# A change to a kernel

A Trainium2 kernel in raw Bass. Each change is traced through the code before it is run; then its result is given, and at the end why.

## The inputs

From the reference program:

~~~python
kernel_name = 'mk_adaln_d1_jaxref_r4_bd6188'
_drawn_inputs = setup_inputs
def setup_inputs(seed: int=0):
    np.random.seed(seed)
    _w = jnp.asarray
    def _L0_attn_setup():
        import jax, jax.numpy as jnp
        import numpy as np
        D_MODEL = 256
        N_HEADS = 16
        SEQ_LEN = 512
        BATCH = 4
        D_HEAD = D_MODEL // N_HEADS
        key = jax.random.key(seed)
        ks = jax.random.split(key, 5)
        s = 1.0 / np.sqrt(D_MODEL)
        x = jax.random.normal(ks[0], (BATCH, SEQ_LEN, D_MODEL), dtype=jnp.float32)
        W_qkv = jax.random.uniform(ks[1], (3 * D_MODEL, D_MODEL), jnp.float32, -s, s)
        b_qkv = jax.random.uniform(ks[2], (3 * D_MODEL,), jnp.float32, -s, s)
        W_o = jax.random.uniform(ks[3], (D_MODEL, D_MODEL), jnp.float32, -s, s)
        b_o = jax.random.uniform(ks[4], (D_MODEL,), jnp.float32, -s, s)
        return {'x': x, 'W_qkv': W_qkv, 'b_qkv': b_qkv, 'W_o': W_o, 'b_o': b_o}
    _L0_attn_in = _L0_attn_setup()
    def _L0_ffn_setup():
        import jax, jax.numpy as jnp
        import numpy as np
        D_MODEL, D_FF, N_EXPERTS, TOP_K = (256, 512, 8, 2)
        B, S = (2, 512)
        key = jax.random.key(seed)
        k1, k2, k3, k4 = jax.random.split(key, 4)
        scale = 0.02
        return {'x': jax.random.normal(k1, (B, S, D_MODEL), dtype=jnp.float32), 'gate_w': jax.random.normal(k2, (D_MODEL, N_EXPERTS), dtype=jnp.float32) * scale, 'w1': jax.random.normal(k3, (N_EXPERTS, D_MODEL, D_FF), dtype=jnp.float32) * scale, 'w2': jax.random.normal(k4, (N_EXPERTS, D_FF, D_MODEL), dtype=jnp.float32) * scale}
    _L0_ffn_in = _L0_ffn_setup()
    _L0_c = _w((lambda *s: np.random.randn(*s).astype(np.float32) * 0.05)(4, 256))
    _L0_wmod = _w((lambda *s: np.random.randn(*s).astype(np.float32) * 0.05)(256, 6 * 256) * 256 ** (-0.5))
    _d = {'L0_attn_x': _L0_attn_in['x'], 'L0_attn_W_qkv': _L0_attn_in['W_qkv'], 'L0_attn_b_qkv': _L0_attn_in['b_qkv'], 'L0_attn_W_o': _L0_attn_in['W_o'], 'L0_attn_b_o': _L0_attn_in['b_o'], 'L0_ffn_gate_w': _L0_ffn_in['gate_w'], 'L0_ffn_w1': _L0_ffn_in['w1'], 'L0_ffn_w2': _L0_ffn_in['w2'], 'L0_c': _L0_c, 'L0_wmod': _L0_wmod}
    _x0 = _d['L0_attn_x']
    _d['L0_attn_x'] = jax.random.normal(jax.random.fold_in(jax.random.key(seed), 1), (4, 1024, 256), dtype=_x0.dtype)
    del _x0
    return _d
def setup_inputs(seed=0):
    import zlib
    import numpy as np
    out = dict(_drawn_inputs(seed))
    spreads = {}
    factors = {'L0_attn_W_qkv': 7.467,
     'L0_attn_b_qkv': 8.0,
     'L0_attn_W_o': 5.903,
     'L0_attn_b_o': 21.513,
     'L0_ffn_gate_w': 4.912,
     'L0_ffn_w1': 4.274,
     'L0_ffn_w2': 4.233,
     'L0_c': 3.062,
     'L0_wmod': 3.011}
    for name, (base, spread) in spreads.items():
        noise = np.random.default_rng([zlib.crc32(name.encode()), seed]).standard_normal(out[name].shape)
        drawn = base * np.exp(spread * noise) if base else spread * noise
        out[name] = jnp.asarray(drawn.astype(out[name].dtype))
    for name, factor in factors.items():
        out[name] = (out[name] * factor).astype(out[name].dtype)
    return out
~~~

## The kernel

This version passes the check below. Parts that the changes do not touch are left out, as marked.

~~~python
from contextlib import ExitStack
import concourse.bass as bass
from concourse import mybir
F32 = mybir.dt.float32
FR = mybir.dt.float32r
BF16 = mybir.dt.bfloat16
I32 = mybir.dt.int32
U32 = mybir.dt.uint32
ACT = mybir.ActivationFunctionType
ALU = mybir.AluOpType
AX = mybir.AxisListType
B, T, D, H = 4, 1024, 256, 16
NT = T // 128
E, FF = 8, 512
NG = 4 * B
NEG = -1.0e30
EPS = 1e-5
NW = 24
LAG = 3
WARM = 16
SLOTS = 5
SEGS = ((0, 3), (3, 4))
NF = (B * T * 2 + E * 127) // 128
NA = -(-((B - 1) * T * 2 - E * 127) // 128)
NL = (B - 1) * T * 2 // 128 + E
PAIRS = (6, 16)
RANGE = ((0, NL), (NA, NF))
EMPTY = 128 * (NF - NA)
def maxima_of(tiles):
    blocks = []
    for h in range(4):
        for q in tiles:
            blocks += [(h, q, 0, 4, False), (h, q, 4, q + 1, True)] if q >= 4 else [(h, q, 0, q + 1, True)]
    return blocks
MAXES_0 = maxima_of(range(4)) + maxima_of(range(4, 8))
MAXES_G = maxima_of(range(8))
NM0 = len(maxima_of(range(4)))
NM = len(MAXES_G)
LEAD = 34
CROW = 1.5
AHEAD = (18, 7)
SCORES = [(f, j, p) for f in range(2) for j in range(4 * f + 4) for p in range(2)]
def maxima(g):
    return MAXES_G if g else MAXES_0
def ahead(g, f):
    return 0 if g else AHEAD[f]
ROWS = [(which, n, part) for which, parts in enumerate(((0, 0, 0, 1, 1, 2), (0, 1, 2, 0, 1, 0)))
        for part in range(3) for n in range(6) if parts[n] == part]
def slot_of(g):
    return (g - (NG - 3)) % 3
def is_cut(n):
    f, j, _ = SCORES[n]
    return j >= 4 * f
def schedule():
    order, at, now = [], {}, [0]
    def run(parts):
        for n, (delay, step) in enumerate(parts):
            if delay and n:
                at.setdefault(now[0] + delay, []).insert(0, [(0, step)] + parts[n + 1:])
                return
            order.append(step)
    def place(w, k, parts):
        at.setdefault(NW * w + k, []).append(parts)
    def stats(b):
        return ([(min(n, 1), ("stat", b, n)) for n in range(NT)]
                + [(0.5, ("rstd", 1, b, n, 2)) for n in range(16)])
    def stats0(half):
        return ([(0, ("stat", 0, 4 * half + n)) for n in range(4)]
                + [(0, ("rstd", 1, 0, n, half)) for n in range(16)])
    def ln2(b, wait=3, pace=1, rest=0.5, n4=4):
        parts, d = [(0, ("x2", b))], 0
        for n in range(NT):
            parts.append((d, ("stat2", b, n)))
            d = 1 if n % pace == pace - 1 else 0
        parts += [(d if n == 0 else rest if n % (n4 if pace > 1 else 1) == 0 else 0, ("rstd", 2, b, n, 2)) for n in range(16)]
        return parts + [(1 if tp else wait, ("h2", b, tp)) for tp in range(4)] + [(1, ("h2st", b))]
    def recip(u, wait=11):
        return [(0, ("lsum", u)), (wait, ("recip", u)), (1, ("lrec", u)), (1, ("lrep", u))]
    def logits(b, tp, rest=0.5):
        return [(0, ("lgt", b, tp)), (1, ("lg", b, tp)), (rest, ("top", b, tp, 0)), (rest, ("top", b, tp, 1))]
    def route(s, rest, many=1):
        return [(0 if n % many else rest, ("route", s, n)) for n in range(NR)]
    def table(s, at, rest, late):
        steps, places = seg_tiles(s) * 2 // PAIRS[s], []
        for c in range(steps):
            places.append((at + 4 * rest * c, [(rest if n else 0, ("hot", s, c, n)) for n in range(4)]))
            places.append((at + 4 * rest * c + 3 * rest + late, [(0, ("tok", s, c))]))
        places.append((at + 4 * rest * steps + late, [(rest, ("table", s, n)) for n in range(5)]))
        return places
    def combine(n):
        return [(0, ("comb", n)), (0.5, ("out_st", n))]
    def one(*step):
        return [(0, step)]
    nw = NW
    for half in range(2):
        place(-3, 0, stats0(half) + [(0, ("mod",))] * (half == 0))
    for half in range(2):
# ... lines 98 to 124 left out
        if u < 2 * B - 1:
            place(2 * u + 2, 7, [(0, ("lsum", u)), (4, ("recip", u)), (1, ("lrec", u)), (2, ("lrep", u))])
            place(2 * u + 2, 17, one("div", u))
    place(0, 18, one("mod2"))
    place(0, 20, one("gates"))
    place(0, 22, one("bvo"))
    for b in range(B - 1):
        for tp, k in enumerate((20, 22, 23, 25)):
            place(4 * b + 4, k, one("out", b, tp))
# ... lines 134 to 142 left out
    for k, parts in table(0, 6, 0.5, 2):
# ... lines 144 to 199 left out
    at = {}
    def place(k, parts):
        at.setdefault(k, []).append(parts)
    place(0, recip(2 * B - 1, 1))
# ... lines 204 to 210 left out
    for k, parts in table(1, 26, 1, 1):
# ... lines 212 to 243 left out
def seg_tiles(s):
    return (SEGS[s][1] - SEGS[s][0]) * NT
ROUTE = ((5, 1, 3, 3, 2, 4, 2, 4, 4, 4, 5), (5, 1, 4, 4, 4, 5, 2, 4, 4, 5, 6))
NR = len(ROUTE[0])
LATE = ()
RING = 10
def gat_ring(n):
    return n % RING if n < 3 * NT else RING + n - 3 * NT
SIGNALS = {
    "warm": {},
    "mod": {"px": 1, "mod": 2},
    "mod2": {"px": 1, "mod2": 6},
    "gates": {"px": 1, "gt": 1, "gd": 16, "gb": 16 * B},
    "stat": {"stat": 2},
    "stat2": {"stat": 2},
# ... lines 259 to 263 left out
    "qk_hi": {"hi": 1, "sub_d": lambda u, *_: int(u == 0), "sub_p": lambda u, *_: int(u > 0)},
    "qk_lo": {"mid": 1, "sub_d": lambda u, *_: int(u == 0), "sub_p": lambda u, *_: int(u > 0)},
    "sd": {"sd0": 32, "sd1": 32, "sd2": 32},
    "rep": {"rep_a": lambda g, half: 192 * (half == 0),
            **{f"rep{i}": (lambda g, half, i=i: (208 if g >= 3 else 192) * (slot_of(g) == i and half > 0)) for i in range(3)}},
    "max": {"m": 1, "mx": 1},
    "cmax": {"cp": 1},
    "crow": {"px": 1, "ct": 1, "cd": 16, "crow_a": lambda g, f: 16 * (f == 0), "crow": lambda g, f: 16 * (f > 0)},
# ... lines 272 to 308 left out
FIRST = {"c0": 16, "gbb": 16 * B, "wm0": 16, "wm1": 16, "ld_xa": 16, "ld_x0": 16, "ld_x1": 16, "ld_x2": 16, "ld_x3": 16, "ld_w": 16, "ld_bq": 16, "ld_o": 48, "ld_gw": 16,
         "ld_io": 32, "const": 13, "tok0": 1, "cu0": 6, "neg": 3, "neg_p": 4, "cs": 1, "po0": 1}
PX_READER = {"mod": ("mod", 1), "mod2": ("mod2", 1), "gates": ("gt", 1), "tr": ("hT", 1), "v": ("v", 1), "qk": ("sf", 1),
             "crow": ("ct", 1), "bvo": ("bvo", 1), "out": ("oa", 1), "lgt": ("h2t", 1), "lg": ("lg", 1), "route": ("route", 1), "tok": ("tok", 1)}
EARLY = {("tr", 0, 0, 0): 0, ("tr", 0, 1, 0): 1, ("qk", 0, 0, 0): 3, ("qk", 0, 1, 0): 4, ("tr", 0, 0, 1): 2, ("tr", 0, 1, 1): 5,
         ("qk", 0, 0, 1): 6, ("qk", 0, 1, 1): 0, ("v", 0, 0): 3, ("v", 0, 1): 4, ("v", 0, 2): 6, ("v", 0, 3): 6}
XN_LAST = {"tr": "px", "gates": "gd", "out": "om", "lg": "px"}
class Signal:
    def __init__(self, sem):
        self.sem, self.n, self.before, self.after = sem, 0, {}, {}
class Lane:
    def __init__(self, eng):
        self.eng, self.seen = eng, {}
    def wait_ge(self, sig, value):
        if value > self.seen.get(sig, 0):
            self.eng.wait_ge(sig.sem, value)
            self.seen[sig] = value
def adaln_block(nc, x, wqkvT, b_qk, b_v, woT, b_o, gate_w, w1, w2, cT, wmod, iota, out):
    ctx = ExitStack()
    def sb(name, shape, dt=F32, c=None):
        return (c or ctx).enter_context(nc.sbuf_tensor(name, shape, dt))
    def ps(name, shape, c=None):
        return (c or ctx).enter_context(nc.psum_tensor(name, shape, F32))
    with ctx:
        ident = sb("ident", [128, 128])
        identb = sb("identb", [128, 128], BF16)
        MT = sb("MT", [128, 128], BF16)
        XB = sb("XB", [128, NT, D])
        G3 = sb("G3", [128, B, 3, D])
        SBB, CBB, GA = [G3[:, :, i, :] for i in range(3)]
        MOD = sb("MOD", [128, 12, B])
        MS = sb("MS", [128, 4, B])
        LG = sb("LG", [128, B * NT, E])
        V8 = sb("V8", [128, B * NT, 8])
        I8 = sb("I8", [128, B * NT, 8], U32)
        IF = sb("IF", [128, B * NT, 2])
        TW = sb("TW", [128, 2, B * NT])
        OH = sb("OH", [128, 2, B * NT, E], BF16)
        OM = sb("OM", [128, B * NT, E], BF16)
        CC = sb("CC", [128, 25, E])
        TI = sb("TI", [128, E], I32)
        TF = sb("TF", [128, 4, E])
        CU = [sb(f"CU{i}", [128, 4 + E]) for i in range(6)]
        RM = sb("RM", [128, E])
        DI = sb("DI", [128, B * NT * 2], I32)
        DF = sb("DF", [128, 2, B * NT * 2])
        TK = sb("TK", [128, 2, NF])
        TM1 = sb("TM1", [128, 2, NF])
        DU = sb("DU", [128, NF - NA])
        TMI = sb("TMI", [128, NF], I32)
        TOK = sb("TOK", [128, NF], U32)
        ROW = sb("ROW", [128, NF], U32)
        TQ = sb("TQ", [1, 2, NF])
        TE = sb("TE", [1, NF], I32)
        IO = sb("IO", [128, 128])
        PI = sb("PI", [128, 1])
        LOW = sb("LOW", [128, 128], BF16)
        ONE = sb("ONE", [128, 128], BF16)
        XN = sb("XN", [128, 4, D])
        H2 = XN[:, 0:2, :].rearrange("p a (k n) -> p (a k) n", k=2)
        BNS = sb("BNS", [128, 2, 6])
        MV = sb("MV", [128, B * NT, 2])
        RS = sb("RS", [128, B * NT])
        RT = sb("RT", [128, B * NT])
        VE = sb("VE", [128, B * NT])
        GW = sb("GW", [128, 2, E])
        att = ExitStack()
        XA = sb("XA", [128, (B - 1) * NT, D], F32, att)
        hT = sb("hT", [128, 2, T], F32, att)
        W = sb("W", [128, 2, 768], F32, att)
        SF = sb("SF", [128, 2, 512], F32, att)
        V = [sb("V0", [128, NT, H, 17], F32, att)]
        SP = sb("SP", [128, 3, 2, T], BF16, att)
        ZR = sb("ZR", [3, T], BF16, att)
        QK = sb("QK", [128, 3, 4, 2, T], BF16, att)
        PR = sb("PR", [128, SLOTS, 2, 512], F32, att)
        V.append(sb("V1", [128, NT, H, 17], F32, att))
        OS = sb("OS", [128, 2, T], F32, att)
        JK = sb("JK", [128, 2, 512], BF16, att)
        MK = sb("MK", [128, 512], BF16, att)
        MXA = sb("MXA", [128, 2, 4, 8], F32, att)
        MXF = sb("MXF", [128, 2, 4, 4], F32, att)
        CR = sb("CR", [128, 4, 8], F32, att)
        CP = sb("CP", [128, 3, 4, 8], BF16, att)
        CPH = sb("CPH", [128, 2, 3, 4, 4], BF16, att)
        CT = sb("CT", [96, 2, 128], BF16, att)
        BO = sb("BO", [128, D], F32, att)
        OP = sb("OP", [128, 2, T], F32, att)
        LP = sb("LP", [128, T], F32, att)
        LC = LP[:, 0:64]
        BVB = LP[:, 0:256].rearrange("p (c n) -> p c n", c=2)
        WO = sb("WO", [128, 2, D], F32, att)
        BQ = sb("BQ", [128, 4], F32, att)
        BV = sb("BV", [128, 2], F32, att)
        CS = sb("CS", [128, 2, B], F32, att)
        TM = sb("TM", [128, 2, D], F32, att)
        GBO = TM[:, 0, :]
        WM0 = LP[:, :].rearrange("p (k n) -> p k n", k=2)
        WM1 = OP
# ... lines 408 to 410 left out
        HOTS = [[sb("OLO0", [128, 2, PAIRS[0], 128], BF16, hot), sb("OHI0", [128, 2, PAIRS[0], NL], BF16, hot),
# ... lines 412 to 418 left out
        XT = sb("XT", [128, 2, 2, 2, 128], FR, ffn)
        HS = sb("HS", [128, 2, FF], F32, ffn)
        HT = sb("HT", [128, 2, 2, 4, 128], FR, ffn)
        YO = sb("YO", [128, 4, D], F32, ffn)
        sb("PAD1", [128, D], F32, ffn)
        XL = sb("XL", [128, 3, D], F32, ffn)
        GB = sb("GB", [128, B, D], F32, ffn)
        end = ExitStack()
        YG = [sb(f"YG{i}", [128, 2, D], F32, end) for i in range(4)]
        XR = [sb(f"XR{i}", [128, D], F32, end) for i in range(4)]
# ... lines 429 to 436 left out
        last = ExitStack()
# ... lines 438 to 440 left out
        PX = ps("PX", [128, 512])
        pat = ExitStack()
        PS = [ps(f"PS{i}", [128, 512], pat) for i in range(3)]
        PM = [ps(f"PM{i}", [128, 512], pat) for i in range(3)]
        PO = ps("PO", [128, 512], pat)
        pat.close()
        pff = ExitStack()
        PHT = [ps(f"PHT{i}", [128, 4, 128], pff) for i in range(2)]
        PY = [ps("PY0", [128, 512], pff)]
        PXT = ps("PXT", [128, 4, 128], pff)
        PH = [ps(f"PH{i}", [128, 512], pff) for i in range(2)]
        PY.append(ps("PY1", [128, 512], pff))
        pff.close()
        CD = nc.dram_tensor("CD", [NG, 96, 128], BF16).ap()
        CDH = nc.dram_tensor("CDH", [2, 48, 128], BF16).ap()
        SD = nc.dram_tensor("SD", [2 * B, 3, 2, 128, T], BF16).ap()
        LD = nc.dram_tensor("LD", [2 * B, 8, T], F32).ap()
        GD = nc.dram_tensor("GD", [32, 128], F32).ap()
        X2 = nc.dram_tensor("X2", [B, T, D], F32).ap()
        H2D = nc.dram_tensor("H2D", [B * T, D], F32).ap()
        LOWS, HIGHS = (W1L, W2L), (W1H, W2H)
        YT = nc.dram_tensor("YT", [EMPTY + B * T * 2, D], F32).ap()
        LR = nc.dram_tensor("LR", [2 * B, 8, T], F32).ap()
        order = schedule()
        names = dict.fromkeys(n for by in (FIRST, *SIGNALS.values()) for n in by)
        S = {n: Signal(ctx.enter_context(nc.semaphore(f"s_{n}"))) for n in names}
# ... lines 467 to 469 left out
        for step in order:
            kind, *a = step
            for n, add in SIGNALS[kind].items():
                S[n].before[step] = S[n].n
                S[n].n += add if isinstance(add, int) else add(*a)
                S[n].after[step] = S[n].n
            if kind in PX_READER and (kind != "route" or a[1] == 1):
                px_before[step] = px_seen.get(EARLY.get(step, 6))
                px_seen[EARLY.get(step, 6)] = step
            if kind in ("norm", "gates", "lgt") or kind == "out" and a[1] % 2 == 0:
# ... lines 480 to 489 left out
        def after(name, *step):
            return S[name], S[name].after[step]
        def px_free(lane, step):
            if px_before[step] is not None:
                name, add = PX_READER[px_before[step][0]]
                lane.wait_ge(S[name], S[name].before[px_before[step]] + add)
        def xn_free(lane, step):
            if xn_before[step] is not None:
                name = XN_LAST[xn_before[step][0]]
                lane.wait_ge(*after(name, *xn_before[step]))
        def bank(step):
            return (*PM, *PS, PX)[EARLY.get(step, 6)]
        def bank_free(lane, i):
            name, add = PX_READER[px_seen[i][0]]
            lane.wait_ge(S[name], S[name].before[px_seen[i]] + add)
        def sub_done(lane, key, stage):
            lane.wait_ge(*after("sub_d" if key[0] == 0 else "sub_p", stage, *key))
        def sd_done(lane, u, part, half=2):
            lane.wait_ge(*after(f"sd{part}", "sd", u, half if u else min(half, 1)))
        def xt(n0, n1):
            return XA[:, n0:n1, :] if n0 < (B - 1) * NT else XB[:, n0 - (B - 1) * NT:n1 - (B - 1) * NT, :]
        def x2_tiles(b):
            return X2[b].rearrange("(t p) d -> p t d", p=128)
        def store_wait(lane, tiles):
            for t in range(tiles - 4, tiles):
                lane.wait_ge(*after(f"ys{t % 4}", "ystore", t))
        def od_wait(lane, g):
            lane.wait_ge(*after(f"od{g % 2}", "od", g))
        def sync_program(eng):
            sp = Lane(eng)
            wm = wmod.rearrange("(k p) n -> p k n", p=128)
            for half, name in enumerate(("ld_xa", "ld_x0")):
                eng.dma_start(xt(4 * half, 4 * half + 4),
                              x[0, 512 * half:512 * half + 512].rearrange("(t p) d -> p t d", p=128)).then_inc(S[name].sem, 16)
            eng.dma_start(BQ[:, :], b_qk).then_inc(S["ld_bq"].sem, 16)
            eng.dma_start(BV[:, :], b_v).then_inc(S["ld_o"].sem, 16)
            eng.dma_start(BO[:, :], b_o.partition_broadcast(128)).then_inc(S["ld_o"].sem, 16)
            eng.dma_start(WO[:, :, :], woT.rearrange("(k p) n -> p k n", p=128)).then_inc(S["ld_o"].sem, 16)
            eng.dma_start(WM1[:, :, :], wm[:, :, 512:1536]).then_inc(S["wm1"].sem, 16)
            for b in range(1, B):
                eng.dma_start(xt(b * NT, (b + 1) * NT),
# ... lines 531 to 534 left out
            for step in order:
                kind, *a = step
                if kind == "gates":
                    sp.wait_ge(*after("gt", "gates"))
                    eng.dma_start(GD, XN[0:32, 0, 0:128]).then_inc(S["gd"].sem, 16)
                    sp.wait_ge(*after("gd", "gates"))
                    for b in range(B):
                        eng.dma_start(G3[:, b, :, :].rearrange("p t (k n) -> p t k n", k=2),
                                      GD.rearrange("(t k b) n -> b t k n", k=2, b=B)[b, 0:3].partition_broadcast(128)
                                      ).then_inc(S["gb"].sem, 16)
                elif kind == "rep":
# ... lines 546 to 550 left out
                    if g == 1:
                        sp.wait_ge(*after(f"rep{slot_of(0)}", "rep", 0, 1))
                    if g >= 3:
                        sp.wait_ge(S["neg"], 3)
                        eng.dma_start(QK[96:99, r, :, 0, :], ZR[:, :].unsqueeze(1).broadcast_to([3, 4, T])
                                      ).then_inc(S[f"rep{r}"].sem, 16)
                    for which, n, part in ROWS:
                        sd_done(sp, u, part, half)
                        eng.dma_start(QK[16 * n:16 * n + 16, r, :, which, sl],
                                      SD[u, part, which, r0:r0 + 64, sl].rearrange("(h r) t -> r h t", r=16)
                                      ).then_inc(S["rep_a" if half == 0 else f"rep{r}"].sem, 16)
                elif kind == "sd":
                    u, half = a
                    for part in range(3):
                        for which in range(2):
# ... lines 566 to 570 left out
                            sl = slice(512 * (half == 1), T - 512 * (half == 0))
                            eng.dma_start(SD[u, part, which, :, sl], SP[:, part, which, sl]).then_inc(S[f"sd{part}"].sem, 16)
                elif kind == "crow":
                    g, f = a
                    sp.wait_ge(*after("ct", "crow", g, f))
                    n, cd = (96, CD[g]) if f == 2 else (48, CDH[f])
                    eng.dma_start(cd, CT[0:n, g % 2 if g else f, :]).then_inc(S["cd"].sem, 16)
                    sp.wait_ge(*after("cd", "crow", g, f))
                    eng.dma_start(QK[96:99, slot_of(g), :, 0, 512 * (f == 1):T - 512 * (f == 0)],
                                  cd.rearrange("(s h q) n -> s h (q n)", s=3, h=4)).then_inc(S["crow" if f else "crow_a"].sem, 16)
                elif kind == "od":
                    g = a[0]
# ... lines 583 to 585 left out
                    if b > 0:
                        sp.wait_ge(*after("px", "out", b - 1, 3))
                    else:
                        sp.wait_ge(*after("px", "mod2"))
                    for i in range(4):
                        row = 16 * ((4 * gi + i) % 8)
                        eng.dma_start(OP[row:row + 16, c, :], OS[32 * i:32 * i + 16, g % 2, :]).then_inc(S[f"od{g % 2}"].sem, 16)
                    eng.dma_start(LD[g // 2, h0:h0 + 4, :], OS[16:128:32, g % 2, :]).then_inc(S[f"od{g % 2}"].sem, 16)
                elif kind == "lsum":
# ... lines 595 to 599 left out
                    else:
                        sp.wait_ge(*after("px", "bvo"))
                    eng.dma_start(LC[:, :], LD[u].rearrange("h (a n) -> (h a) n", a=16)).then_inc(S["lsum"].sem, 16)
                elif kind == "lrec":
# ... lines 604 to 620 left out
                elif kind == "wload":
                    i, e = a
                    if i == 0:
# ... lines 624 to 626 left out
                        else:
# ... lines 628 to 631 left out
                            for part in range(3):
                                sd_done(sp, 2 * B - 1, part)
                            sp.wait_ge(*after(f"rep{slot_of(NG - 1)}", "rep", NG - 1, 2))
                        eng.dma_start(W1L[:, e, :, :].bitcast(F32), w1[e].rearrange("(k p) f -> p k f", p=128)).then_inc(S[f"w0{e}"].sem, 16)
                    else:
                        sp.wait_ge(*after("st", "score", NG - 2, len(SCORES) - 1, 1))
                        sp.wait_ge(*after("px", "tok", 0, seg_tiles(0) * 2 // PAIRS[0] - 1))
# ... lines 639 to 668 left out
        def gpsimd_program(eng):
# ... lines 670 to 673 left out
            def turn(name):
                if newest:
                    po.wait_ge(S[newest[0]], done[newest[0]])
                done[name] += 1
                newest[:] = [name]
# ... lines 679 to 708 left out
            for step in order:
# ... lines 710 to 723 left out
                elif kind == "max" and a == [0, 0]:
                    po.wait_ge(*after("m", *step))
                    for g in (1, 2):
                        for which, value in ((0, 0.0), (1, -1.0)):
                            turn("neg_p")
                            eng.memset(QK[96:128, slot_of(g), :, which, :], value).then_inc(S["neg_p"].sem, 1)
                elif kind == "div" and a[0] != 6:
                    u = a[0]
                    po.wait_ge(*after("lrep", "lrep", u))
                    turn("div_p")
                    eng.tensor_tensor(OP[:, u % 2, :], OP[:, u % 2, :], LP[:, :], ALU.mult).then_inc(S["div_p"].sem, 1)
                elif kind == "out":
# ... lines 736 to 738 left out
                    turn("om")
                    eng.tensor_tensor(buf, buf, GA[:, b:b + 1, :].broadcast_to([128, 2, D]), ALU.mult).then_inc(S["om"].sem, 1)
                    xs = xt(b * NT + 2 * tp, b * NT + 2 * tp + 2)
                    po.wait_ge(S["om"], S["om"].before[step] + 1)
# ... lines 743 to 745 left out
                elif kind == "bias":
                    b, tp = a
                    xs = xt(b * NT + 2 * tp, b * NT + 2 * tp + 2)
                    if tp == 0:
                        po.wait_ge(*after("gb", "gates"))
                        po.wait_ge(*after("bvo", "bvo"))
                        turn("gbo")
                        eng.tensor_tensor(GBO, GA[:, b, :], BO[:, :], ALU.mult).then_inc(S["gbo"].sem, 1)
                    po.wait_ge(*after("norm", "norm", b, 1))
                    turn("bias")
                    eng.tensor_tensor(xs, xs, GBO.unsqueeze(1).broadcast_to([128, 2, D]), ALU.add).then_inc(S["bias"].sem, 1)
                elif kind == "h2" and a[0] < B - 1:
                    b, tp = a
                    xs = xt(b * NT + 2 * tp, b * NT + 2 * tp + 2)
                    po.wait_ge(*after("h2a", *step))
                    turn("h2")
                    eng.tensor_tensor(xs, xs, CBB[:, b:b + 1, :].broadcast_to([128, 2, D]), ALU.mult).then_inc(S["h2"].sem, 1)
                    po.wait_ge(S["h2"], S["h2"].before[step] + 1)
                    turn("h2")
                    eng.tensor_tensor(xs, xs, SBB[:, b:b + 1, :].broadcast_to([128, 2, D]), ALU.add).then_inc(S["h2"].sem, 1)
                elif kind == "xload":
                    t = a[0]
                    po.wait_ge(*after("table", "table", int(t >= NA), 4))
                    for b in range(B if t >= NA else B - 1):
                        po.wait_ge(S[f"h2s{b}"], 16)
# ... lines 771 to 774 left out
                    eng.indirect_dma_start(
                        XL[:, t % 3, :], None, H2D[0:(B if t >= NA else B - 1) * T, :], bass.IndirectOffsetOnAxis(ap=TOK[:, t:t + 1], axis=0),
                        bounds_check=(B if t >= NA else B - 1) * T - 1, oob_is_err=True).then_inc(S[f"xl{t % 3}"].sem, 16)
                elif kind == "ystore":
                    t = a[0]
                    po.wait_ge(*after("yo", "down", t))
                    eng.indirect_dma_start(
                        YT, bass.IndirectOffsetOnAxis(ap=ROW[:, t:t + 1], axis=0), YO[:, t % 4, :], None,
                        bounds_check=EMPTY - 1 + B * T * 2, oob_is_err=True).then_inc(S[f"ys{t % 4}"].sem, 16)
                elif kind == "split" and a == [1, 1]:
                    low, high = LOWS[1], HIGHS[1]
# ... lines 786 to 796 left out
        def scalar_program(eng):
            ac = Lane(eng)
            eng.dma_start(CS[:, :, :], cT.rearrange("(k p) b -> p k b", p=128)).then_inc(S["c0"].sem, 16)
            eng.dma_start(WM0[:, :, :], wmod.rearrange("(k p) n -> p k n", p=128)[:, :, 0:512]).then_inc(S["wm0"].sem, 16)
            eng.dma_start(W[:, :, :], wqkvT.rearrange("(k p) n -> p k n", p=128)).then_inc(S["ld_w"].sem, 16)
            ac.wait_ge(S["c0"], 16)
            eng.activation(CS[:, :, :], CS[:, :, :], ACT.Silu).then_inc(S["cs"].sem, 1)
# ... lines 804 to 928 left out
        def vector_program(eng):
            dv = Lane(eng)
            def passed(dv, s, which, c):
                tiles, first = (slice(0, NF), CU[1][0:1, 4:4 + E]) if s == 0 else (slice(NA, NF), TF[0:1, 3, :])
                for n, e in enumerate(which):
                    dv.wait_ge(S["route"], c + n)
                    eng.scalar_tensor_tensor(out=TQ[:, 1, tiles], in0=IO[0:1, tiles], scalar=first[:, e:e + 1], in1=TQ[:, 1, tiles],
                                             op0=ALU.is_ge, op1=ALU.add).then_inc(S["route"].sem, 1)
            def route(dv, step, s, part):
# ... lines 938 to 944 left out
                def wide(t):
                    return t.unsqueeze(1).broadcast_to([128, nt, E])
# ... lines 947 to 989 left out
                elif part == 4 and s == 0:
                    eng.tensor_tensor(front[:, 4:4 + E], CU[2][:, 4:4 + E], CU[2][:, 0:E], ALU.add).then_inc(rt.sem, 1)
                    eng.tensor_tensor(RM[:, :], RM[:, :], count, ALU.add).then_inc(rt.sem, 1)
                elif part == 4:
                    eng.tensor_tensor(beyond[:, 4:4 + E], CU[5][:, 4:4 + E], CU[5][:, 0:E], ALU.add).then_inc(rt.sem, 1)
                    eng.tensor_scalar(base, experts, all_tiles, 128.0, ALU.add, ALU.mult).then_inc(rt.sem, 1)
                    dv.wait_ge(rt, c + 1)
                    eng.tensor_tensor(more, beyond[:, 3:3 + E], experts, ALU.subtract).then_inc(rt.sem, 1)
                    dv.wait_ge(rt, c + 2)
                    eng.tensor_tensor(base, base, RM[:, :], ALU.add).then_inc(rt.sem, 1)
                elif part == 5 and s == 0:
                    eng.tensor_scalar(full, CU[0][:, 4:4 + E], 128.0, None, ALU.mult).then_inc(rt.sem, 1)
                    eng.tensor_scalar(base, front[:, 3:3 + E], 128.0, None, ALU.mult).then_inc(rt.sem, 1)
                    eng.tensor_tensor(more, experts, front[:, 4:4 + E], ALU.subtract).then_inc(rt.sem, 1)
                    dv.wait_ge(rt, c + 3)
                    eng.tensor_scalar(more, more, all_tiles, 128.0, ALU.add, ALU.mult).then_inc(rt.sem, 1)
                elif part == 5:
                    eng.tensor_scalar(more, more, float(E - 1), 128.0, ALU.add, ALU.mult).then_inc(rt.sem, 1)
                    eng.tensor_scalar(new, beyond[:, 3:3 + E], all_tiles, float(E), ALU.add, ALU.add).then_inc(rt.sem, 1)
                    eng.tensor_scalar(full, RM[:, :], -1.0, 128.0, ALU.mult, ALU.add).then_inc(rt.sem, 1)
# ... lines 1010 to 1012 left out
                elif part == 6:
                    eng.tensor_tensor(cn, rk, wide(full), ALU.is_ge).then_inc(rt.sem, 1)
                    dv.wait_ge(rt, c + 1)
                    eng.tensor_tensor(cn, cn, wide(more), ALU.mult).then_inc(rt.sem, 1)
                elif part == 7:
                    eng.tensor_tensor(rk, rk, wide(base), ALU.add).then_inc(rt.sem, 1)
# ... lines 1019 to 1040 left out
                    eng.scalar_tensor_tensor(out=DF[:, 0, js], in0=DF[:, 1, js], scalar=-128.0, in1=pairs[:, js], op0=ALU.mult,
                                             op1=ALU.add).then_inc(rt.sem, 1)
                    passed(dv, s, (4, 5, 6) if s == 0 else (4, 5, 6, 7), c + 2)
            eng.memset(QK[96:128, slot_of(0), :, 0, :], 0.0).then_inc(S["neg"].sem, 1)
            eng.memset(QK[96:128, slot_of(0), :, 1, :], -1.0).then_inc(S["neg"].sem, 1)
            eng.memset(ZR[:, :], 0.0).then_inc(S["neg"].sem, 1)
            for i in range(6):
                eng.memset(CU[i][:, 0:4], 0.0).then_inc(S["cu0"].sem, 1)
            eng.memset(TK[:, :, :], 0.0).then_inc(S["tok0"].sem, 1)
            eng.memset(PO[:, :], 0.0).then_inc(S["po0"].sem, 1)
            for step in order:
# ... lines 1052 to 1054 left out
                    eng.tensor_copy(MOD[:, 0:4, :].rearrange("p a b -> p (a b)"), PX[:, 0:4 * B]).then_inc(S["mod"].sem, 1)
                    dv.wait_ge(S["mod"], 1)
                    eng.tensor_scalar(MOD[:, 2:4, :], MOD[:, 2:4, :], 1.0, None, ALU.add).then_inc(S["mod"].sem, 1)
                elif kind == "mod2":
                    mod2, G, sgn = S["mod2"], MOD[:, 8:12, :], MS[:, :, :]
                    dv.wait_ge(*after("px", *step))
                    eng.tensor_copy(MOD[:, 4:12, :].rearrange("p a b -> p (a b)"), PX[:, 0:8 * B]).then_inc(mod2.sem, 1)
                    dv.wait_ge(mod2, 1)
                    eng.tensor_scalar(MOD[:, 6:8, :], MOD[:, 6:8, :], 1.0, None, ALU.add).then_inc(mod2.sem, 1)
                    eng.tensor_scalar(sgn, G, 0.0, 2.0, ALU.is_ge, ALU.mult).then_inc(mod2.sem, 1)
                    dv.wait_ge(mod2, 3)
                    eng.tensor_scalar(sgn, sgn, -1.0, None, ALU.add).then_inc(mod2.sem, 1)
                    dv.wait_ge(mod2, 4)
                    eng.tensor_tensor(G, G, sgn, ALU.mult).then_inc(mod2.sem, 1)
                    dv.wait_ge(mod2, 5)
                    eng.scalar_tensor_tensor(out=G, in0=G, scalar=0.25, in1=sgn, op0=ALU.max, op1=ALU.mult).then_inc(mod2.sem, 1)
                elif kind in ("stat", "stat2"):
                    b, n = a
# ... lines 1073 to 1125 left out
                elif kind == "bvo":
                    dv.wait_ge(S["ld_o"], 48)
                    dv.wait_ge(*after("px", "mod"))
                    for c in range(2):
                        eng.tensor_copy(BVB[:, c, :], BV[:, c:c + 1].broadcast_to([128, 128])).then_inc(S["bvb"].sem, 1)
                    dv.wait_ge(*after("px", *step))
                    eng.tensor_tensor(BO[:, :], PX[:, 0:D], BO[:, :], ALU.add).then_inc(S["bvo"].sem, 1)
# ... lines 1133 to 1338 left out
        def tensor_program(eng):
            pe = Lane(eng)
            expert = {}
            def expert_of(t):
                pe.wait_ge(*after("table", "table", int(t >= NA), 4))
                return eng.value_load(TE[0:1, t:t + 1], min_val=0, max_val=E - 1)
            def products(out_, stat, high, low, v, n):
                for j, (part, wt) in enumerate(((0, high), (0, low), (1, high))):
                    for c in range(n):
                        last = eng.matmul(out_, stat[:, part, c, :], wt[:, bass.ds(v, 1), c, :].rearrange("p a n -> p (a n)"),
                                          start=(j == 0 and c == 0), stop=(j == 2 and c == n - 1))
                return last
            def mod_columns(WM, cols):
                for i, col in enumerate(cols):
                    for k in range(2):
                        last = eng.matmul(PX[:, i * B:(i + 1) * B], WM[:, k, col:col + 128], CS[:, k, :], start=(k == 0),
                                          stop=(k == 1))
                return last
# ... lines 1357 to 1359 left out
            for step in order:
                kind, *a = step
                if kind == "mod":
                    pe.wait_ge(S["cs"], 1)
                    pe.wait_ge(S["wm0"], 16)
                    mod_columns(WM0, (0, 128, 256, 384)).then_inc(S["px"].sem, 1)
                elif kind == "mod2":
                    pe.wait_ge(S["wm1"], 16)
                    px_free(pe, step)
                    mod_columns(WM1, (256, 384, 512, 640, 0, 128, 768, 896)).then_inc(S["px"].sem, 1)
                elif kind == "gates":
                    pe.wait_ge(*after("mod2", "mod2"))
                    px_free(pe, step)
                    eng.transpose(PX[0:32, 0:128], MOD[:, 4:12, :].rearrange("p a b -> p (a b)"),
                                  ident[:, :]).then_inc(S["px"].sem, 1)
# ... lines 1375 to 1381 left out
                    last.then_inc(S["px"].sem, 1)
# ... lines 1383 to 1392 left out
                    last.then_inc(S["px"].sem, 1)
                elif kind == "qk":
# ... lines 1395 to 1400 left out
                    eng.matmul(bank(step)[:, :], W[:, 1, col:col + 128], hT[:, 1, half * 512:(half + 1) * 512], start=False,
                               stop=True).then_inc(S["px"].sem, 1)
                elif kind == "warm":
                    pe.wait_ge(S["po0"], 1)
                    for n in range(2):
                        eng.matmul(PO[:, 0:384], identb[:, :], MK[:, 0:384], start=True, stop=True)
                elif kind == "max":
# ... lines 1408 to 1410 left out
                    if g == 0 and n < NM0:
                        pe.wait_ge(*after("rep_a", "rep", 0, 0))
                    else:
                        pe.wait_ge(*after(f"rep{r}", "rep", g, 2 if g else 1))
                    pe.wait_ge(S["neg"], 2)
                    if g > 0:
                        pe.wait_ge(S["neg_p"], 4)
                    if m >= 3:
                        pe.wait_ge(S["mx"], m - 2)
                    else:
                        bank_free(pe, m)
                    eng.matmul(PM[m % 3][:, 0:128 * (k1 - k0)], QK[:, r, h, 0, qt * 128:(qt + 1) * 128],
                               QK[:, r, h, 1, k0 * 128:k1 * 128], start=True, stop=True).then_inc(S["m"].sem, 1)
                elif kind == "crow":
                    g, f = a
                    n, cp = (96, CP) if f == 2 else (48, CPH[:, f])
# ... lines 1427 to 1429 left out
                                  cp[:, :, :, :].rearrange("p s h q -> p (s h q)"), identb[:, :]).then_inc(S["px"].sem, 1)
                elif kind == "bvo":
                    pe.wait_ge(*after("bvb", "bvo"))
                    px_free(pe, step)
                    eng.matmul(PX[:, 0:D], BVB[:, 0, :], WO[:, 0, :], start=True, stop=False)
                    eng.matmul(PX[:, 0:D], BVB[:, 1, :], WO[:, 1, :], start=False, stop=True).then_inc(S["px"].sem, 1)
                elif kind == "score":
                    g, n, i = a
                    f, j, pair = SCORES[n]
                    c0, m, r, h = 128 * max(0, j - 4 * f), ring_s[step], slot_of(g), 2 * pair + i
                    pe.wait_ge(*after("crow", "crow", g, 2 if g else 1) if g or f else after("crow_a", "crow", 0, 0))
                    if m >= 3:
                        pe.wait_ge(S["exp"], m - 2)
                    else:
                        bank_free(pe, 3 + m)
                    last = eng.matmul(PS[m % 3][:, c0:512], QK[:, r, h, 1, j * 128:(j + 1) * 128],
                                      QK[:, r, h, 0, 512 * f + c0:512 * f + 512], start=True, stop=True)
                    if is_cut(n):
                        pe.wait_ge(S["const"], 8)
                        last = eng.matmul(PS[m % 3][:, c0:c0 + 128], identb[:, :], MT[:, :], start=False, stop=True,
# ... lines 1450 to 1478 left out
                    last.then_inc(S["px"].sem, 1)
# ... lines 1480 to 1487 left out
                    last.then_inc(S["px"].sem, 1)
# ... lines 1489 to 1495 left out
                    last.then_inc(S["px"].sem, 1)
# ... lines 1497 to 1505 left out
                    last.then_inc(S["px"].sem, 1)
                elif kind == "route" and a[1] == 1:
                    s = a[0]
                    n0, nt = SEGS[s][0] * NT, seg_tiles(s)
                    om, end = OM[:, n0:n0 + nt, :].rearrange("p a n -> p (a n)"), (nt + 1) * E
                    pe.wait_ge(*after("route", "route", s, 0))
                    pe.wait_ge(S["const"], 13)
                    px_free(pe, step)
# ... lines 1514 to 1518 left out
                    last.then_inc(S["px"].sem, 1)
# ... lines 1520 to 1562 left out
        def _(eng):
            sync_program(eng)
        @block.gpsimd
        def _(eng):
            gpsimd_program(eng)
        @block.scalar
        def _(eng):
            scalar_program(eng)
        @block.vector
        def _(eng):
            vector_program(eng)
        @block.tensor
        def _(eng):
            tensor_program(eng)
def kernel(**inputs):
    import numpy as np
    import concourse.bacc as bacc
    from concourse import mybir as mb
    from concourse.bass_utils import run_bass_kernel_spmd
    nc = bacc.Bacc("TRN2", target_bir_lowering=False, num_devices=1)
    src = {
        "x": inputs["L0_attn_x"],
        "wqkvT": np.asarray(inputs["L0_attn_W_qkv"]).T,
        "b_qk": np.asarray(inputs["L0_attn_b_qkv"])[0:512].reshape(4, 128).T,
        "b_v": np.asarray(inputs["L0_attn_b_qkv"])[512:768].reshape(2, 128).T,
        "woT": np.asarray(inputs["L0_attn_W_o"]).T,
        "b_o": inputs["L0_attn_b_o"],
# ... lines 1590 to 1597 left out
    for name, a in src.items():
        a = np.ascontiguousarray(a)
        arrays[f"in_{name}"] = a
        args.append(nc.dram_tensor(f"in_{name}", a.shape, mb.dt.from_np(a.dtype), kind="ExternalInput").ap())
    args.append(nc.dram_tensor("out_0", (4, 1024, 256), mb.dt.float32, kind="ExternalOutput").ap())
# ... lines 1603 to 1606 left out
~~~

## The check

Each version is built for the chip and then run in the instruction-level simulator with its race detector on. The run must end, and the outputs must be finite and agree with the reference within bounds. A version can fail by a data race, a semaphore race, a deadlock, NaN or inf, wrong values, a read of memory that it has not written, or a refusal by the build. The simulator fills memory that was never written with NaN and refuses most reads of bytes that still belong to an earlier tile.

## Change 1, to the kernel above

~~~diff
--- before.py
+++ after.py
@@ -44,8 +44,7 @@
     return MAXES_G if g else MAXES_0
 def ahead(g, f):
     return 0 if g else AHEAD[f]
-ROWS = [(which, n, part) for which, parts in enumerate(((0, 0, 0, 1, 1, 2), (0, 1, 2, 0, 1, 0)))
-        for part in range(3) for n in range(6) if parts[n] == part]
+ROWS = ((0, 0, 3, 0, 0), (0, 3, 2, 1, 0), (1, 5, 1, 0, 1), (1, 3, 2, 0, 1), (0, 5, 1, 2, 0), (1, 0, 3, 0, 1))
 def slot_of(g):
     return (g - (NG - 3)) % 3
 def is_cut(n):
@@ -125,9 +124,10 @@
         if u < 2 * B - 1:
             place(2 * u + 2, 7, [(0, ("lsum", u)), (4, ("recip", u)), (1, ("lrec", u)), (2, ("lrep", u))])
             place(2 * u + 2, 17, one("div", u))
-    place(0, 18, one("mod2"))
-    place(0, 20, one("gates"))
-    place(0, 22, one("bvo"))
+    for i in range(8):
+        place(0, i - 33.5, one("mod2", i))
+    place(1, 12, one("gates"))
+    place(0, -20, one("bvo"))
     for b in range(B - 1):
         for tp, k in enumerate((20, 22, 23, 25)):
             place(4 * b + 4, k, one("out", b, tp))
@@ -252,7 +252,7 @@
 SIGNALS = {
     "warm": {},
     "mod": {"px": 1, "mod": 2},
-    "mod2": {"px": 1, "mod2": 6},
+    "mod2": {"px": lambda i: int(i == 7), "mod2": lambda i: 6 * (i == 7)},
     "gates": {"px": 1, "gt": 1, "gd": 16, "gb": 16 * B},
     "stat": {"stat": 2},
     "stat2": {"stat": 2},
@@ -264,8 +264,8 @@
     "qk_hi": {"hi": 1, "sub_d": lambda u, *_: int(u == 0), "sub_p": lambda u, *_: int(u > 0)},
     "qk_lo": {"mid": 1, "sub_d": lambda u, *_: int(u == 0), "sub_p": lambda u, *_: int(u > 0)},
     "sd": {"sd0": 32, "sd1": 32, "sd2": 32},
-    "rep": {"rep_a": lambda g, half: 192 * (half == 0),
-            **{f"rep{i}": (lambda g, half, i=i: (208 if g >= 3 else 192) * (slot_of(g) == i and half > 0)) for i in range(3)}},
+    "rep": {"rep_a": lambda g, half: 96 * (half == 0),
+            **{f"rep{i}": (lambda g, half, i=i: (112 if g >= 3 else 96) * (slot_of(g) == i and half > 0)) for i in range(3)}},
     "max": {"m": 1, "mx": 1},
     "cmax": {"cp": 1},
     "crow": {"px": 1, "ct": 1, "cd": 16, "crow_a": lambda g, f: 16 * (f == 0), "crow": lambda g, f: 16 * (f > 0)},
@@ -380,7 +380,7 @@
         V = [sb("V0", [128, NT, H, 17], F32, att)]
         SP = sb("SP", [128, 3, 2, T], BF16, att)
         ZR = sb("ZR", [3, T], BF16, att)
-        QK = sb("QK", [128, 3, 4, 2, T], BF16, att)
+        QK = sb("QK", [128, 3, 2, 4, T], BF16, att)
         PR = sb("PR", [128, SLOTS, 2, 512], F32, att)
         V.append(sb("V1", [128, NT, H, 17], F32, att))
         OS = sb("OS", [128, 2, T], F32, att)
@@ -473,7 +473,7 @@
                 S[n].before[step] = S[n].n
                 S[n].n += add if isinstance(add, int) else add(*a)
                 S[n].after[step] = S[n].n
-            if kind in PX_READER and (kind != "route" or a[1] == 1):
+            if kind in PX_READER and (kind != "route" or a[1] == 1) and (kind != "mod2" or a[0] == 0):
                 px_before[step] = px_seen.get(EARLY.get(step, 6))
                 px_seen[EARLY.get(step, 6)] = step
             if kind in ("norm", "gates", "lgt") or kind == "out" and a[1] % 2 == 0:
@@ -552,12 +552,15 @@
                         sp.wait_ge(*after(f"rep{slot_of(0)}", "rep", 0, 1))
                     if g >= 3:
                         sp.wait_ge(S["neg"], 3)
-                        eng.dma_start(QK[96:99, r, :, 0, :], ZR[:, :].unsqueeze(1).broadcast_to([3, 4, T])
+                        eng.dma_start(QK[96:99, r, 0, :, :], ZR[:, :].unsqueeze(1).broadcast_to([3, 4, T])
                                       ).then_inc(S[f"rep{r}"].sem, 16)
-                    for which, n, part in ROWS:
-                        sd_done(sp, u, part, half)
-                        eng.dma_start(QK[16 * n:16 * n + 16, r, :, which, sl],
-                                      SD[u, part, which, r0:r0 + 64, sl].rearrange("(h r) t -> r h t", r=16)
+                    for which, n, count, part, more in ROWS:
+                        parts = slice(part, part + 1 + more * (count - 1))
+                        for k in range(parts.start, parts.stop):
+                            sd_done(sp, u, k, half)
+                        rows = SD[u, parts, which, r0:r0 + 64, sl].rearrange("a (r h) t -> a r h t", r=16)
+                        eng.dma_start(QK[16 * n:16 * (n + count), r, which, :, sl].rearrange("(a r) h t -> a r h t", r=16),
+                                      rows if more else rows.broadcast_to([count, 16, 4, sl.stop - sl.start])
                                       ).then_inc(S["rep_a" if half == 0 else f"rep{r}"].sem, 16)
                 elif kind == "sd":
                     u, half = a
@@ -576,7 +579,7 @@
                     n, cd = (96, CD[g]) if f == 2 else (48, CDH[f])
                     eng.dma_start(cd, CT[0:n, g % 2 if g else f, :]).then_inc(S["cd"].sem, 16)
                     sp.wait_ge(*after("cd", "crow", g, f))
-                    eng.dma_start(QK[96:99, slot_of(g), :, 0, 512 * (f == 1):T - 512 * (f == 0)],
+                    eng.dma_start(QK[96:99, slot_of(g), 0, :, 512 * (f == 1):T - 512 * (f == 0)],
                                   cd.rearrange("(s h q) n -> s h (q n)", s=3, h=4)).then_inc(S["crow" if f else "crow_a"].sem, 16)
                 elif kind == "od":
                     g = a[0]
@@ -586,7 +589,7 @@
                     if b > 0:
                         sp.wait_ge(*after("px", "out", b - 1, 3))
                     else:
-                        sp.wait_ge(*after("px", "mod2"))
+                        sp.wait_ge(*after("px", "mod2", 7))
                     for i in range(4):
                         row = 16 * ((4 * gi + i) % 8)
                         eng.dma_start(OP[row:row + 16, c, :], OS[32 * i:32 * i + 16, g % 2, :]).then_inc(S[f"od{g % 2}"].sem, 16)
@@ -726,7 +729,7 @@
                     for g in (1, 2):
                         for which, value in ((0, 0.0), (1, -1.0)):
                             turn("neg_p")
-                            eng.memset(QK[96:128, slot_of(g), :, which, :], value).then_inc(S["neg_p"].sem, 1)
+                            eng.memset(QK[96:128, slot_of(g), which, :, :], value).then_inc(S["neg_p"].sem, 1)
                 elif kind == "div" and a[0] != 6:
                     u = a[0]
                     po.wait_ge(*after("lrep", "lrep", u))
@@ -1041,8 +1044,8 @@
                     eng.scalar_tensor_tensor(out=DF[:, 0, js], in0=DF[:, 1, js], scalar=-128.0, in1=pairs[:, js], op0=ALU.mult,
                                              op1=ALU.add).then_inc(rt.sem, 1)
                     passed(dv, s, (4, 5, 6) if s == 0 else (4, 5, 6, 7), c + 2)
-            eng.memset(QK[96:128, slot_of(0), :, 0, :], 0.0).then_inc(S["neg"].sem, 1)
-            eng.memset(QK[96:128, slot_of(0), :, 1, :], -1.0).then_inc(S["neg"].sem, 1)
+            eng.memset(QK[96:128, slot_of(0), 0, :, :], 0.0).then_inc(S["neg"].sem, 1)
+            eng.memset(QK[96:128, slot_of(0), 1, :, :], -1.0).then_inc(S["neg"].sem, 1)
             eng.memset(ZR[:, :], 0.0).then_inc(S["neg"].sem, 1)
             for i in range(6):
                 eng.memset(CU[i][:, 0:4], 0.0).then_inc(S["cu0"].sem, 1)
@@ -1055,7 +1058,7 @@
                     eng.tensor_copy(MOD[:, 0:4, :].rearrange("p a b -> p (a b)"), PX[:, 0:4 * B]).then_inc(S["mod"].sem, 1)
                     dv.wait_ge(S["mod"], 1)
                     eng.tensor_scalar(MOD[:, 2:4, :], MOD[:, 2:4, :], 1.0, None, ALU.add).then_inc(S["mod"].sem, 1)
-                elif kind == "mod2":
+                elif kind == "mod2" and a[0] == 7:
                     mod2, G, sgn = S["mod2"], MOD[:, 8:12, :], MS[:, :, :]
                     dv.wait_ge(*after("px", *step))
                     eng.tensor_copy(MOD[:, 4:12, :].rearrange("p a b -> p (a b)"), PX[:, 0:8 * B]).then_inc(mod2.sem, 1)
@@ -1348,8 +1351,8 @@
                         last = eng.matmul(out_, stat[:, part, c, :], wt[:, bass.ds(v, 1), c, :].rearrange("p a n -> p (a n)"),
                                           start=(j == 0 and c == 0), stop=(j == 2 and c == n - 1))
                 return last
-            def mod_columns(WM, cols):
-                for i, col in enumerate(cols):
+            def mod_columns(WM, cols, first=0):
+                for i, col in enumerate(cols, first):
                     for k in range(2):
                         last = eng.matmul(PX[:, i * B:(i + 1) * B], WM[:, k, col:col + 128], CS[:, k, :], start=(k == 0),
                                           stop=(k == 1))
@@ -1364,11 +1367,15 @@
                     pe.wait_ge(S["wm0"], 16)
                     mod_columns(WM0, (0, 128, 256, 384)).then_inc(S["px"].sem, 1)
                 elif kind == "mod2":
-                    pe.wait_ge(S["wm1"], 16)
-                    px_free(pe, step)
-                    mod_columns(WM1, (256, 384, 512, 640, 0, 128, 768, 896)).then_inc(S["px"].sem, 1)
+                    i = a[0]
+                    if i == 0:
+                        pe.wait_ge(S["wm1"], 16)
+                        px_free(pe, step)
+                    last = mod_columns(WM1, (256, 384, 512, 640, 0, 128, 768, 896)[i:i + 1], i)
+                    if i == 7:
+                        last.then_inc(S["px"].sem, 1)
                 elif kind == "gates":
-                    pe.wait_ge(*after("mod2", "mod2"))
+                    pe.wait_ge(*after("mod2", "mod2", 7))
                     px_free(pe, step)
                     eng.transpose(PX[0:32, 0:128], MOD[:, 4:12, :].rearrange("p a b -> p (a b)"),
                                   ident[:, :]).then_inc(S["px"].sem, 1)
@@ -1419,8 +1426,8 @@
                         pe.wait_ge(S["mx"], m - 2)
                     else:
                         bank_free(pe, m)
-                    eng.matmul(PM[m % 3][:, 0:128 * (k1 - k0)], QK[:, r, h, 0, qt * 128:(qt + 1) * 128],
-                               QK[:, r, h, 1, k0 * 128:k1 * 128], start=True, stop=True).then_inc(S["m"].sem, 1)
+                    eng.matmul(PM[m % 3][:, 0:128 * (k1 - k0)], QK[:, r, 0, h, qt * 128:(qt + 1) * 128],
+                               QK[:, r, 1, h, k0 * 128:k1 * 128], start=True, stop=True).then_inc(S["m"].sem, 1)
                 elif kind == "crow":
                     g, f = a
                     n, cp = (96, CP) if f == 2 else (48, CPH[:, f])
@@ -1442,8 +1449,8 @@
                         pe.wait_ge(S["exp"], m - 2)
                     else:
                         bank_free(pe, 3 + m)
-                    last = eng.matmul(PS[m % 3][:, c0:512], QK[:, r, h, 1, j * 128:(j + 1) * 128],
-                                      QK[:, r, h, 0, 512 * f + c0:512 * f + 512], start=True, stop=True)
+                    last = eng.matmul(PS[m % 3][:, c0:512], QK[:, r, 1, h, j * 128:(j + 1) * 128],
+                                      QK[:, r, 0, h, 512 * f + c0:512 * f + 512], start=True, stop=True)
                     if is_cut(n):
                         pe.wait_ge(S["const"], 8)
                         last = eng.matmul(PS[m % 3][:, c0:c0 + 128], identb[:, :], MT[:, :], start=False, stop=True,
@@ -1579,11 +1586,14 @@
     import concourse.bacc as bacc
     from concourse import mybir as mb
     from concourse.bass_utils import run_bass_kernel_spmd
+    w_qkv, b_qkv = np.asarray(inputs["L0_attn_W_qkv"]), np.asarray(inputs["L0_attn_b_qkv"])
+    def by_row(a):
+        return a.reshape(8, 4, 16, -1).transpose(0, 2, 1, 3).reshape(a.shape)
     nc = bacc.Bacc("TRN2", target_bir_lowering=False, num_devices=1)
     src = {
         "x": inputs["L0_attn_x"],
-        "wqkvT": np.asarray(inputs["L0_attn_W_qkv"]).T,
-        "b_qk": np.asarray(inputs["L0_attn_b_qkv"])[0:512].reshape(4, 128).T,
+        "wqkvT": np.concatenate([by_row(w_qkv[0:512]), w_qkv[512:768]]).T,
+        "b_qk": by_row(b_qkv[0:512]).reshape(4, 128).T,
         "b_v": np.asarray(inputs["L0_attn_b_qkv"])[512:768].reshape(2, 128).T,
         "woT": np.asarray(inputs["L0_attn_W_o"]).T,
         "b_o": inputs["L0_attn_b_o"],
~~~

### Trace

**Step 1. The hunks in order.**
- `ROWS`: 12 entries become 6 tuples `(which, n, count, part, more)`.
- `schedule`: `mod2` becomes eight steps at -33.5 to -26.5. `gates` moves from 20 to 36 (24·1 + 12), and `bvo` from 22 to -20.
- `SIGNALS`: `mod2` signals on piece 7 only; `rep` adds 96 or 112 instead of 192 or 208.
- `QK`: [128,3,4,2,T] becomes [128,3,2,4,T], with equal bytes.
- `px_before`/`px_seen`: only piece 0 of `mod2` is recorded.
- Sync `rep`: six DMAs with a split partition dim, and a broadcast source where `more` is 0. The `ZR`, crow and od lines follow the new layout and step name.
- Pool and Vector memsets of `QK`, and the Vector `mod2` branch on piece 7.
- - Tensor: `mod_columns` takes `first`; `mod2` pieces; `gates` waits for `mod2` piece 7; `max` and `score` index the new layout.
- `kernel`: `by_row` permutes the Q/K weight rows and biases.

**Step 2. Do the six tuples cover the old twelve rows?** The old parts are (0,0,0,1,1,2) for which 0 and (0,1,2,0,1,0) for which 1.
- Which 0: `(0,0,3,0,0)` puts part 0 in n 0 to 2; `(0,3,2,1,0)` puts part 1 in n 3 and 4; `(0,5,1,2,0)` puts part 2 in n 5.
- Which 1: `(1,0,3,0,1)` slices parts 0:3 into n 0 to 2; `(1,3,2,0,1)` slices 0:2 into n 3 and 4; `(1,5,1,0,1)` puts part 0 in n 5.

All twelve match, and the last block ends at partition 96, below the crow rows.

**Step 3. Do the counts match?** Six DMAs of 16 give 96. With `g >= 3` the `ZR` DMA adds 16, giving 112. Half 0 increments `rep_a` by 96. For g = 0, half 1 gives `rep{i}` 96. The sums agree with `SIGNALS`.

**Step 4. Is each source part written before it is read?** `for k in range(parts.start, parts.stop): sd_done(sp, u, k, half)` waits for each part in the slice: 0, 1 and 2 for the last tuple, 0 alone for the broadcast one. No part is read without its own wait.

**Step 5. Does the head permutation agree end to end?** `reshape(8, 4, 16, -1).transpose(0, 2, 1, 3)` puts old row 64b + 16h + r at 64b + 4r + h. The source view `"a (r h) t -> a r h t", r=16` reads row 4r + h of a 64-row block as (r, h). So `QK[16n + r, slot, which, h, :]` gets dim r of head h. For r = 5, h = 2, old row 37 is at 22, and 4·5 + 2 = 22. The 512 rows are eight blocks, four for Q and four for K; the bias uses the same permutation and V rows 512:768 stay put. Values agree.

**Step 6. Shapes of the DMAs.** With count 3 and half 0 the destination is [3,16,4,512]. The source is [1,16,4,512], broadcast to [3,16,4,512]; `part` is sliced, so the size-1 dim exists. With `more`, the source has three parts. Four dims also occur in the `G3` load. Fine as shapes.

**Step 7. Is the destination legal?** `"(a r) h t -> a r h t"` gives dim 0 a step of 16 partitions and dim 1 a step of one. The Trainium skill's DMA page says a DMA takes the partition from dim 0 only, and that a non-leading dim which steps whole partitions builds but mis-addresses on the chip. The two dims do merge exactly into one run of 16·count partitions. Whether the builder folds them, or the simulator addresses flatly, no printed line shows. This is a real risk, not settled.

**Step 8. Are all `QK` users moved?** The memsets cover `QK[96:128, slot, which, :, :]`; `ZR` and crow write `[96:99, slot, 0, :, ...]`; `max` and `score` read `[:, r, 0/1, h, ...]`. Which and head are swapped in every printed use. Rows 0 to 95 come from the six DMAs, so all 128 contracted partitions are written.

**Step 9. `mod2` in pieces.** Piece i writes `PX[:, 4i:4i+4]`, as `enumerate(cols, first)` gives index i; columns 0 to 31 are covered after piece 7. The skill says `start` clears has-written bits over the bank, not data. Each two-matmul group is finished before the next begins, so earlier columns survive. Only piece 7 increments `px`, and PE matmuls complete in program order, so Vector's `after("px", *step)` covers all eight.

**Step 10. Could another step take `PX` between pieces?** A later PX step waits for `before[(mod2,0)] + 1` = 1 on `mod2`, which Vector raises only after piece 7. A PX step between pieces 0 and 7 would therefore stall PE for ever. `LEAD = 34` suggests the pieces are interleaved with the first `max` steps, which use `PM`, and `AHEAD` = 18 suggests crow comes later. The placement of the remaining `v` and `qk` steps is left out, so this cannot be confirmed.

**Step 11. Aliases.** `WM1` is `OP`: od for b = 0 waits `after("px", "mod2", 7)`. `BVB` lies in `LP`, over `WM0`: Vector waits `after("px", "mod")` first, and the first `lsum` waits `after("px", "bvo")`. `bvo` at -20 waits `ld_o` 48, whose DMAs have no waits.

**Step 12. `gates` at 36.** It waits for `mod2` piece 7. XN order is derived from `order`, so `xn_free` follows the move. `bias` waits for `gb` on Pool; its placement is left out, and no printed cycle closes through it.

**Step 13. Forecast.** Layout, counts, permutation and waits agree. The riskiest new access is the split-partition destination of step 7: its dims merge to a plain run, but no printed line shows the merge. Next is a hidden PX user in step 10. No printed line establishes a fault, so a pass is the likelier forecast.

Verdict before the run: it passes the check (chance of passing: 72 in 100).

### Result

The version was refused by the build.

~~~text
AssertionError: Cannot rearrange SBTensorHandle or PSumTensorHandle across different partitions
  line 1613, in kernel: adaln_block(nc, *args)
  line 1569, in adaln_block: @block.sync
  line 1571, in _: sync_program(eng)
  line 562, in sync_program: eng.dma_start(QK[16 * n:16 * (n + count), r, which, :, sl].rearrange("(a r) h t -> a r h t", r=16),
~~~

## Trying a fix

Step 7 already holds the fault: the destination `QK[16 * n:16 * (n + count), r, which, :, sl]` is split by `"(a r) h t -> a r h t"`, and the builder refuses that split of an SBUF tensor's partitions. The repair must keep them as one dim, so each source must merge into 16·count even rows, without a broadcast.

~~~diff
--- before.py
+++ after.py
@@ -45,5 +45,5 @@
 def ahead(g, f):
     return 0 if g else AHEAD[f]
-ROWS = ((0, 0, 3, 0, 0), (0, 3, 2, 1, 0), (1, 5, 1, 0, 1), (1, 3, 2, 0, 1), (0, 5, 1, 2, 0), (1, 0, 3, 0, 1))
+ROWS = ((0, 0, 1, 0), (0, 1, 1, 0), (1, 5, 1, 0), (0, 2, 2, 0), (1, 3, 2, 0), (0, 4, 2, 1), (1, 0, 3, 0))
 def slot_of(g):
     return (g - (NG - 3)) % 3
@@ -265,6 +265,6 @@
     "qk_lo": {"mid": 1, "sub_d": lambda u, *_: int(u == 0), "sub_p": lambda u, *_: int(u > 0)},
     "sd": {"sd0": 32, "sd1": 32, "sd2": 32},
-    "rep": {"rep_a": lambda g, half: 96 * (half == 0),
-            **{f"rep{i}": (lambda g, half, i=i: (112 if g >= 3 else 96) * (slot_of(g) == i and half > 0)) for i in range(3)}},
+    "rep": {"rep_a": lambda g, half: 112 * (half == 0),
+            **{f"rep{i}": (lambda g, half, i=i: (128 if g >= 3 else 112) * (slot_of(g) == i and half > 0)) for i in range(3)}},
     "max": {"m": 1, "mx": 1},
     "cmax": {"cp": 1},
@@ -454,5 +454,5 @@
         CD = nc.dram_tensor("CD", [NG, 96, 128], BF16).ap()
         CDH = nc.dram_tensor("CDH", [2, 48, 128], BF16).ap()
-        SD = nc.dram_tensor("SD", [2 * B, 3, 2, 128, T], BF16).ap()
+        SD = nc.dram_tensor("SD", [2 * B, 2, 3, 128, T], BF16).ap()
         LD = nc.dram_tensor("LD", [2 * B, 8, T], F32).ap()
         GD = nc.dram_tensor("GD", [32, 128], F32).ap()
@@ -555,11 +555,10 @@
                         eng.dma_start(QK[96:99, r, 0, :, :], ZR[:, :].unsqueeze(1).broadcast_to([3, 4, T])
                                       ).then_inc(S[f"rep{r}"].sem, 16)
-                    for which, n, count, part, more in ROWS:
-                        parts = slice(part, part + 1 + more * (count - 1))
-                        for k in range(parts.start, parts.stop):
+                    for which, n, count, part in ROWS:
+                        for k in range(part, part + count):
                             sd_done(sp, u, k, half)
-                        rows = SD[u, parts, which, r0:r0 + 64, sl].rearrange("a (r h) t -> a r h t", r=16)
-                        eng.dma_start(QK[16 * n:16 * (n + count), r, which, :, sl].rearrange("(a r) h t -> a r h t", r=16),
-                                      rows if more else rows.broadcast_to([count, 16, 4, sl.stop - sl.start])
+                        rows = SD[u, which, part:part + count, :, sl].rearrange("a (r h) t -> (a r) h t", r=16)
+                        eng.dma_start(QK[16 * n:16 * (n + count), r, which, :, sl],
+                                      rows[:, r0 // 16:r0 // 16 + 4, :]
                                       ).then_inc(S["rep_a" if half == 0 else f"rep{r}"].sem, 16)
                 elif kind == "sd":
@@ -573,5 +572,5 @@
                                     sp.wait_ge(*after(("hi", "mid")[part], ("qk_hi", "qk_lo")[part], u, which, n))
                             sl = slice(512 * (half == 1), T - 512 * (half == 0))
-                            eng.dma_start(SD[u, part, which, :, sl], SP[:, part, which, sl]).then_inc(S[f"sd{part}"].sem, 16)
+                            eng.dma_start(SD[u, which, part, :, sl], SP[:, part, which, sl]).then_inc(S[f"sd{part}"].sem, 16)
                 elif kind == "crow":
                     g, f = a
@@ -1589,5 +1588,5 @@
     w_qkv, b_qkv = np.asarray(inputs["L0_attn_W_qkv"]), np.asarray(inputs["L0_attn_b_qkv"])
     def by_row(a):
-        return a.reshape(8, 4, 16, -1).transpose(0, 2, 1, 3).reshape(a.shape)
+        return a.reshape(4, 8, 16, -1).transpose(0, 2, 1, 3).reshape(a.shape)
     nc = bacc.Bacc("TRN2", target_bir_lowering=False, num_devices=1)
     src = {
~~~

`SD` now steps 128·T per part and 8·T per r, so part and r merge, and both sides become [16·count, 4, columns]. Seven DMAs give 112, or 128 with `ZR`. The permutation puts dim r of head h at 8r + h in each 128-row block. The risks are the left-out definition of `r0`, likely 0 or 64, any left-out `SD` user, and a `PX` user between the `mod2` pieces. The first two look small beside the third. Chance of passing: 80 in 100.

The patched version passed the check.

The pass confirms that the whole patch builds and agrees with the reference; it was not run on a chip. It cures the fault, at the price of seven DMAs instead of six and of the broadcast source. "each source must merge" claims too much: the message refuses only the destination's regrouping. The new `SD` order and head permutation were not tested apart, and `r0` as "likely 0 or 64" is a guess at a left-out line.

## Why change 1 failed

The deciding rule is the assertion's: dim 0 of an SBUF or PSUM handle is the partition, and a `rearrange` may not regroup across it, even where the pieces form one contiguous run. The Trainium skill's DMA page agrees in substance that the partition comes from dim 0 alone. Before the change, each DMA wrote one 16-row block, `QK[16 * n:16 * n + 16, r, :, which, sl]`, with dim 0 left whole.

On a chip. The build refuses this version, so no program exists and nothing reaches a chip.

The trace in hindsight. Step 7 went wrong. It named the right operand and a rule close to the deciding one, then wrote "Whether the builder folds them, or the simulator addresses flatly, no printed line shows", and step 13 let a pass win. The printed code leaned the other way. The destinations of the `crow` and `ZR` DMAs keep dim 0 whole; the splitting for `crow` is done on a DRAM view, and the `ZR` DMA splits nothing. The printed SBUF rearranges, such as those of `H2`, `BVB`, `WM0` and the `G3` destination, regroup only later dims and keep `p`.

Step 6 holds for the shapes alone. The `G3` load that it cites uses `"p t (k n) -> p t k n"`, which never splits `p`, so it is no precedent for the split.

Steps 2, 3 and 5 recount correctly. Step 4 is right that every part read has its own wait, but its "0 alone for the broadcast one" is inexact: `(0, 3, 2, 1, 0)` also broadcasts, and it waits for part 1. The patched version keeps the eight `mod2` pieces and passed, so step 10's suspected stall did not occur.

To carry over. When a change adds a `rearrange` to an SBUF or PSUM operand, check that it does not split or regroup dim 0, even where the pieces form one contiguous run. For a DMA, do the blocking on the DRAM side or with separate DMAs.
